# A change to a kernel

A Trainium2 kernel in raw Bass. Each change is traced through the code before it is run; then its result is given, and at the end why.

## The inputs

From the reference program:

~~~python
kernel_name = 'mk_xattn_ffn_d1_seqx_r2_0e7031'
~~~

The reference program's inputs, by name, type and shape:

~~~text
x: float32 [16, 256, 512]
ctx_1024: float32 [16, 256, 512]
L0_xattn_wq: float32 [512, 512]
L0_xattn_wk: float32 [512, 512]
L0_xattn_wv: float32 [512, 512]
L0_xattn_wo_w: float32 [512, 512]
L0_xattn_wo_b: float32 [512]
L0_ffn_W_in: float32 [512, 2048]
L0_ffn_b_in: float32 [2048]
L0_ffn_W_out: float32 [2048, 512]
L0_ffn_b_out: float32 [512]
~~~

## The kernel

This version passes the check below. Parts that the changes do not touch are left out, as marked.

~~~python
from contextlib import ExitStack
import numpy as np
import concourse.bass as bass
from concourse import mybir
ACT = mybir.ActivationFunctionType
ALU = mybir.AluOpType
AX_X = mybir.AxisListType.X
F32 = mybir.dt.float32
F32R = mybir.dt.float32r
BF16 = mybir.dt.bfloat16
F16 = mybir.dt.float16
I32 = mybir.dt.int32
ABSMAX = bass.bass_isa.ReduceOp.absmax
P = 128
NB, S, D = 16, 256, 512
H, DK = 16, 32
FF = 2048
TOK = NB * S
KC = D // P
NC4 = H // KC
WINDOW = 128
STACK = P // DK
MROW = 3 * DK
SLOTS = 8
HOT = DK + NC4 - 1
FC = FF // P
TT = 512
NT = TOK // TT
SUB = TT // P
KEPT = 2
SPILT = NT - KEPT
EPS = 1e-5
# ... lines 33 to 36 left out
MAGIC = 1.5 * 2.0 ** 23
NEG = float(np.finfo(np.float32).min)
# ... lines 39 to 43 left out
def constants():
# ... lines 45 to 48 left out
    lay = lambda a: np.ascontiguousarray(a.reshape(2, P, S).transpose(1, 0, 2).reshape(P, 2 * S).astype(np.float32))
    rope = np.stack([lay(cos), lay(sin)], 1)
    q, k = np.arange(S)[:, None], np.arange(S)[None, :]
    mask = folded(folded(np.where(np.abs(q - k) <= WINDOW, 0.0, NEG).astype(np.float32), 0), 1)
# ... lines 53 to 62 stand in the diff
    ctx_cols = ctx_d.rearrange("(c p) t -> p c t", p=P)
    x1_d = nc.dram_tensor("x1_scratch", [TOK, D], F32, kind="Internal").ap()
    x1_rows = x1_d.rearrange("(n s p) d -> n p s d", p=P, s=2)
    x1_tiles = x1_d.rearrange("(n u p) d -> n p u d", p=P, u=SUB)
# ... lines 67 to 71 left out
    with ExitStack() as ctx:
        def sem(name):
            return ctx.enter_context(nc.semaphore(name))
        def sb(name, shape, dt=F32, where=ctx):
            return where.enter_context(nc.sbuf_tensor(name, shape, dt))
        win_int = sb("win_int", [P, KC, FF], BF16)
        ident = sb("ident", [P, P])
        ident_b = sb("ident_b", [P, P], BF16)
        ln2_r = sb("ln2_r", [P, 2 * NB])
        ln2_b = sb("ln2_b", [P, 2 * NB])
        ymax = sb("ymax", [P, 2 * NB])
        win_amax = sb("win_amax", [P, FC])
        b_in = sb("b_in", [P, FC])
        tiny = sb("tiny", [P, 8])
        magic_c = sb("magic_c", [P, 1])
        ln2_mv = sb("ln2_mv", [P, 2 * NB, 2])
        pa = ExitStack()
        w_hi, w_lo = {}, {}
# ... lines 90 to 92 left out
        rope = sb("rope", [P, 2, 2, S], F32, pa)
        mask = sb("mask", [P, 3 * P], F32, pa)
        sel = sb("sel", [P, H], F32, pa)
# ... lines 96 to 102 left out
        t_hi = sb("t_hi", [P, KC, S], F32R, pa)
        t_lo = sb("t_lo", [P, KC, S], F32R, pa)
        ctx_raw = sb("ctx_raw", [P, KC, S], F32, pa)
        cT_hi = sb("cT_hi", [P, KC, S], F32R, pa)
# ... lines 107 to 112 stand in the diff
        roped = sb("roped", [P, KC, S], F32, pa)
        w_raw = sb("w_raw", [P, D], F32, pa)
        w_q = sb("w_q", [P, D], BF16, pa)
        row_max = sb("row_max", [P, 2, H], F32, pa)
        neg_max = sb("neg_max", [P, 2, P], F32, pa)
        den_r = neg_max[:].rearrange("p a q -> p (a q)")
# ... lines 119 to 124 left out
        veps2 = roped[:, 0, 0:2 * NB]
        nt_t2 = roped[:, 1, 0:2 * NB]
# ... lines 127 to 130 left out
        xq = sb("xq", [P, 2, SUB, D], F32, pb)
        wout_int = sb("wout_int", [P, FC, D], BF16, pb)
        h_kept = sb("h_kept", [P, KEPT * FC, TT], F32, pb)
        qT_hi = sb("qT_hi", [P, 2, KC, TT], BF16, pb)
        qT_lo = sb("qT_lo", [P, 2, KC, TT], BF16, pb)
# ... lines 136 to 141 left out
        g_scale = sb("g_scale", [P, FC], F32, pb)
        wout_amax = sb("wout_amax", [P, FC], F32, pb)
        wout_pow = sb("wout_pow", [P, FC], F32, pb)
        wout_man = sb("wout_man", [P, FC], F32, pb)
        wp_s = sb("wp_s", [P, 2, 4], F32, pb)
        h_int = sb("h_int", [P, 4, TT], F32, pb)
        g_hi = sb("g_hi", [P, 4, TT], F16, pb)
        g_lo = sb("g_lo", [P, 4, TT], F16, pb)
        o_out = sb("o_out", [P, 2, D], F32, pb)
        pb.close()
        bank = [ctx.enter_context(nc.psum_tensor(f"bank{i}", [P, 512], F32)) for i in range(8)]
        ring = bank[0:2]
        third = [bank[i] for i in (0, 1, 6, 0, 1, 6, 0, 1, 0, 1, 2, 0, 1, 2, 0, 1)]
        before = [max([m for m in range(n) if third[m] is third[n]], default=None) for n in range(H)]
        kv_bank = bank[2:4]
        q_bank = bank[4:6]
# ... lines 158 to 170 stand in the diff
        v_mm, o_mm, v_done = sem("v_mm"), sem("o_mm"), sem("v_done")
        qk_mm = {n: sem(n + "_mm") for n in ("q", "k")}
        rope_step = {n: sem(f"rope_{n}_step") for n in ("q", "k")}
        hi_done = {n: sem(n + "_hi_done") for n in ("q", "k")}
        lo_done = {n: sem(n + "_lo_done") for n in ("q", "k")}
        stacked = {n: [sem(f"{n}_stacked{i}") for i in range(NC4)] for n in ("q", "k")}
# ... lines 177 to 184 stand in the diff
        passed = sem("passed")
# ... lines 186 to 195 stand in the diff
        xc_b = sem("xc_b")
        hint_done, g_done, ghi_done, glo_done, y_mm, y_done = (
            sem(n) for n in ("hint_done", "g_done", "ghi_done", "glo_done", "y_mm", "y_done"))
        y_out = [sem(f"y_out{i}") for i in range(2)]
        ROPE_OPS = 6
        WQ_OPS = 7
# ... lines 202 to 207 stand in the diff
        def steps(e, step):
            step(0, 0, False, False, True, True)
            step(1, 1, False, True, True, True)
# ... lines 211 to 214 left out
        def wait(e, s, value):
            if isinstance(value, int) and value <= 0:
                return
            e.wait_ge(s, value)
        def chain(e, s, base, separate=False):
            n = [0]
            def link(ins):
                n[0] += 1
                ins.then_inc(s, 1)
                e.wait_ge(s, base + n[0])
                if separate:
                    apart(e)
            link.count = n
            return link
        def rsqrt_seed(dve, link, v, r):
            link(dve.tensor_scalar(r.bitcast(I32), v.bitcast(I32), 1, None, ALU.logical_shift_right))
            link(dve.tensor_scalar(r.bitcast(I32), r.bitcast(I32), -1.0, RSQRT_SEED, ALU.mult, ALU.add))
        def rsqrt(dve, link, v, r, tmp):
            for _ in range(3):
                link(dve.tensor_tensor(tmp, r, r, ALU.mult))
                link(dve.scalar_tensor_tensor(out=tmp, in0=tmp, scalar=-0.5, in1=v, op0=ALU.mult, op1=ALU.mult))
                link(dve.scalar_tensor_tensor(out=r, in0=tmp, scalar=1.5, in1=r, op0=ALU.add, op1=ALU.mult))
# ... lines 237 to 245 left out
        def _(sp):
# ... lines 247 to 277 left out
            def spread_shares(j):
                sp.wait_ge(den_done, j + 1)
                sp.dma_start(den_d.rearrange("m (i s) -> (m i) s", s=S), den_r).then_inc(den_out, 16)
                sp.wait_ge(den_out, 16 * (j + 1))
                rows = den_d.rearrange("m (o e) -> m o e", o=1).to_broadcast([P // NC4, NC4, NC4 * S])
                sp.dma_start(share, rows).then_inc(share_in, 16)
# ... lines 284 to 303 left out
            sp.wait_ge(w_lo_done, 3)
            sp.dma_start(weight_stage["wo"], wsrc["wo"]).then_inc(w_in["wo"], 16)
            def stack_part(n, i, r, part):
                sp.dma_start(STACKS[n][DK * r:DK * (r + 1), KC * i:KC * (i + 1)].bitcast(F32),
                             part[n][DK * i:DK * (i + 1)].bitcast(F32)).then_inc(stacked[n][i], 16)
# ... lines 309 to 321 left out
                stack_part("q", i, 2, part_lo)
            for i in range(2, NC4):
                stack_part("q", i, 0, part_hi)
# ... lines 325 to 330 stand in the diff
                    spread_shares(b - 1)
                if has_xt:
                    load_xln(b + 2)
# ... lines 334 to 353 left out
            for b in range(NB - 4, NB):
                if b == NB - 1:
                    sp.wait_ge(qk_mm["k"], 2 * NB)
# ... lines 357 to 363 stand in the diff
            sp.wait_ge(a_done, 4)
            sp.dma_start(b_out[:], t["b_out"]).then_inc(b_out_in, 16)
            def load_wout(j, par):
                wait(sp, wo_chain, WO_OPS * (j - 1))
# ... lines 368 to 372 left out
            def tile_b(n, par, spilt, more):
                load_wout(2 * n, 0)
                load_wout(2 * n + 1, 1)
                if spilt:
                    store_hidden(n)
                if more:
                    load_xq(n + 2, par)
# ... lines 380 to 419 left out
        def _(pe):
# ... lines 421 to 425 left out
            def x_transposes(j, s):
# ... lines 427 to 431 left out
                for c in range(KC):
                    mm = pe.transpose(q_bank[s][:, c * P:(c + 1) * P], x_ln[:, s, c * P:(c + 1) * P], ident[:])
                mm.then_inc(xt_mm, 1)
            def v_tile(j, s, chunks=range(KC)):
# ... lines 436 to 439 left out
                for c in chunks:
                    tok = slice(s * P, (s + 1) * P)
                    mm = split3(pv_bank[s][:], (cT_hi[:, c, tok], cT_lo[:, c, tok]),
# ... lines 443 to 445 left out
            def qk_tile(j, which, half):
# ... lines 447 to 461 left out
                for a in range(2):
                    e = slice((2 * half + a) * P, (2 * half + a + 1) * P)
                    for c in range(KC):
                        mm = split3(dst[:, a * S:(a + 1) * S], (w_hi[w][:, c, e], w_lo[w][:, c, e]),
                                    (src[0][:, c], src[1][:, c]), c == 0, c == KC - 1)
                mm.then_inc(qk_mm[which], 1)
            def o_products(j, has_proj):
                for s in range(2):
                    tok = slice(s * P, (s + 1) * P)
                    pe.wait_ge(ot_hi, 2 * j + s + 1)
                    pe.wait_ge(ot_lo, 2 * j + s + 1)
                    if s == 0:
                        pe.wait_ge(w_lo_done, 5)
                    if has_proj:
                        pe.wait_ge(rope_step["k"], ROPE_OPS * (j + 3))
                    else:
                        pe.wait_ge(res_done, 2 * j)
                    for c in range(KC):
                        parts = ((t_hi, "hi"), (t_hi, "lo"), (t_lo, "hi"))
                        for m, (part, w) in enumerate(parts):
                            mm = pe.matmul(kv_bank[s][:], part[:, c, tok], (w_hi if w == "hi" else w_lo)["wo"][:, c],
                                           start=c == 0 and m == 0, stop=c == KC - 1 and m == 2)
                            if c == KC - 1 and m == 2:
                                mm.then_inc(o_mm, 1)
                            yield
# ... lines 487 to 507 left out
            def scores_t(b, n, has_o, has_proj):
# ... lines 509 to 524 left out
                for kb in range(2):
                    mm = pe.matmul(third[n][:, kb * S:(kb + 1) * S], k_st[:, n, kb * P:(kb + 1) * P],
                                   q_st[:, n], start=True, stop=True)
                mm.then_inc(st_mm, 1)
            def weighted(b, par, i, kb):
# ... lines 530 to 536 left out
                for c in range(KC):
                    n = KC * i + c
                    mm = pe.matmul(pv_bank[i // 2][DK * c:DK * (c + 1), (i % 2) * S:(i % 2 + 1) * S],
# ... lines 540 to 542 left out
            def denominators(b, i, kb, has_proj):
# ... lines 544 to 548 left out
                for c in range(KC):
                    n = KC * i + c
                    mm = pe.matmul(den_bank[DK * c:DK * (c + 1), 0:S], one_hot, probs[:, n % SLOTS, kb],
# ... lines 552 to 559 left out
            def w_transposes(b, has_proj):
# ... lines 561 to 566 left out
                for c in range(KC):
                    mm = pe.transpose(dst[:, c * P:(c + 1) * P], w_q[:, c * P:(c + 1) * P], ident_b[:])
# ... lines 569 to 585 left out
            def step(b, par, has_c, has_o, has_proj, has_xt):
# ... lines 587 to 607 left out
                for n, count in enumerate((1, 2, 2, 3, 1, 1, 1, 0, 1, 1, 1, 0, 1, 1, 0, 0)):
                    scores_t(b, n, has_o, has_proj)
                    some(count)
                    if n in (7, 11, 15):
                        clump(b, par, n // KC - 1, has_proj)
                assert next(heavy, "none") == "none"
# ... lines 614 to 627 stand in the diff
                    for c in range(KC):
                        mm = pe.transpose(bank[4 + c][:, u * P:(u + 1) * P], xq[:, par, u, c * P:(c + 1) * P], ident[:])
                mm.then_inc(qt_mm, 1)
            def hidden_chunk(n, par, f):
                wait(pe, gelu_done, FC * n + f - 3)
                for c in range(KC):
                    if f == 0:
                        pe.wait_ge(qt_lo, KC * n + c + 1)
                    for part in (qT_hi, qT_lo):
# ... lines 637 to 649 stand in the diff
                tile_b(2 * i + 1, 1, True)
            for n in range(SPILT, NT):
# ... lines 652 to 672 stand in the diff
                act.wait_ge(rope_step[which], ROPE_OPS * (j + 1))
                for i in range(NC4):
                    wait(act, stacked[which][i], STAGED * j)
                act.copy(part_hi[which][:], src[:]).then_inc(hi_done[which], 1)
            def ctx_hi(j):
                act.wait_ge(ctx_in, 16 * (j + 1))
                wait(act, v_mm, 2 * j)
                act.copy(cT_hi[:], ctx_raw[:]).then_inc(c_hi, 1)
            def norm1(j):
                act.wait_ge(ln1_chain, LN1_OPS * (j + 1))
                for s in range(2):
                    act.activation(x_ln[:, s], x_ln[:, s], ACT.Identity, bias=nmr[:, s:s + 1],
                                   scale=rstd[:, s:s + 1]).then_inc(ln1_norm, 1)
            def lead(src, s, done):
                act.copy(t_hi[:, :, s * P:(s + 1) * P], src[s][:].rearrange("p (c t) -> p c t", c=KC)).then_inc(done, 1)
            def xt_lead(j, s):
                act.wait_ge(xt_mm, 2 * j + s + 1)
                lead(q_bank, s, xt_hi)
            def oT_copy(j, half):
                act.wait_ge(pv_mm, NC4 * j + 2 * (half + 1))
                if half == 0:
# ... lines 694 to 700 stand in the diff
                act.copy(t_hi[:, :, tok], oT[:, :, tok]).then_inc(ot_hi, 1)
            def v_copy(j, par, s):
                act.wait_ge(v_mm, 2 * j + s + 1)
                act.copy(v_sb[:, par, s], pv_bank[s][:].rearrange("p (h d) -> p h d", h=H)).then_inc(v_done, 1)
            def centre(j, s):
                act.wait_ge(ln2_chain, LN2_OPS * j + 3 * s + 2)
                if s == 0:
                    wait(act, dmax_done, 2 * j - 1)
                act.activation(rt[:, s].rearrange("p c t -> p (c t)"), x_res[:, s], ACT.Identity, bias=mv[:, 1, s, 0:1], scale=-1.0).then_inc(y2_done, 1)
# ... lines 710 to 713 left out
            def softmax_exp(b, n):
                act.wait_ge(st_mm, H * b + n + 1)
                if n % KC == 0:
# ... lines 717 to 722 stand in the diff
            def wk_hi(half):
                act.wait_ge(wk_in[half], 16)
                e = slice(half * S, (half + 1) * S)
                act.copy(w_hi["wk"][:, :, e], weight_stage["wk"][:, :, e]).then_inc(w_hi_done, 1)
# ... lines 727 to 734 left out
            act.wait_ge(ident_in, 32)
            act.copy(k_st[MROW:P], sel[MROW:P].rearrange("p (h o) -> p h o", o=1).to_broadcast([P - MROW, H, S])).then_inc(sel_done, 1)
# ... lines 737 to 742 left out
            def step(b, par, has_c, has_o, has_proj, has_xt):
# ... lines 744 to 756 left out
                max_copy(b, 0, slice(2, KC))
                for n in range(H):
                    softmax_exp(b, n)
                    if n == 4 and has_proj:
# ... lines 761 to 766 stand in the diff
                        centre(b - 1, 0)
                if has_o:
                    centre(b - 1, 1)
                oT_copy(b, 1)
                act.wait_ge(wt_mm, b + 1)
                act.copy(win_int[:, :, bass.ds(b * P, P)],
                         q_bank[0][:].bitcast(BF16)[:, 0:D].rearrange("p (c f) -> p c f", c=KC)).then_inc(wt_done, 1)
            steps(act, step)
            ot_lead(NB - 1, 0, False)
            ot_lead(NB - 1, 1, False)
            centre(NB - 1, 0)
            centre(NB - 1, 1)
# ... lines 779 to 785 stand in the diff
                    col = bass.ds(SUB * n + u, 1)
                    act.activation(xq[:, par, u], xq[:, par, u], ACT.Identity, bias=x_b[:, col],
                                   scale=x_a[:, col]).then_inc(z_done, 1)
            def lead(n, par):
                act.wait_ge(qt_mm, n + 1)
                for c in range(KC):
                    act.copy(qT_hi[:, par, c], bank[4 + c][:]).then_inc(qt_hi, 1)
            def tile_b(n, par, spilt, more):
                for f in range(FC):
                    act.wait_ge(h_mm, FC * n + f + 1)
                    if spilt:
                        if f < 4:
                            wait(act, h_out[f], 64 * n)
                            wait(act, hmax_done, FC * n + f - 3)
                        else:
                            act.wait_ge(h_out[f % 4], 64 * n + 16 * (f // 4))
                            act.wait_ge(hmax_done, FC * n + f - 3)
                        dst = h_ring[:, f % 4]
                    else:
                        dst = h_kept[:, (n - SPILT) * FC + f]
# ... lines 806 to 816 stand in the diff
                tile_b(2 * i, 0, True, True)
                tile_b(2 * i + 1, 1, True, True)
            for n in range(SPILT, NT):
                tile_b(n, n % 2, False, n + 1 < NT)
            act.wait_ge(cset, 4)
            def lead_c(i, f):
                act.wait_ge(g_done, FC * i + f + 1)
                if f >= 4:
                    act.wait_ge(y_mm, FC * i + f - 3)
                else:
                    wait(act, y_mm, FC * i + f - 3)
                act.copy(g_hi[:, f % 4], h_int[:, f % 4]).then_inc(ghi_done, 1)
            def scale_c(i, f, src, spilt):
                if spilt:
                    act.wait_ge(h_in[f % LOADS], 16 * (FC // LOADS) * src + 16 * (f // LOADS) + 16)
                wait(act, glo_done, FC * i + f - 3)
                wait(act, ghi_done, FC * i + f - 3)
# ... lines 834 to 845 stand in the diff
                tile_c(i, i, False, (i + 1, False) if i + 1 < KEPT else (0, True))
            with act.Fori(0, SPILT - 1) as i:
                tile_c(KEPT + i, i, True, (i + 1, True))
            tile_c(NT - 1, SPILT - 1, True, None)
        @block.vector
        def _(dve):
# ... lines 852 to 855 left out
            def ln1(j):
# ... lines 857 to 860 left out
                wait(dve, ln1_norm, 2 * j)
# ... lines 862 to 867 left out
            def ln2_moments(j, s):
                dve.wait_ge(res_done, 2 * j + s + 1)
                link = chain(dve, ln2_chain, LN2_OPS * j + 3 * s)
                moments(link, x_res, 1, s)
                link(dve.tensor_copy(ln2_mv[:, bass.ds(2 * j + s, 1)], mv[:, 1, s:s + 1]))
            def largest(j, s):
# ... lines 874 to 879 stand in the diff
                    dve.wait_ge(xres_b, 2 * (j + 1))
                dve.tensor_tensor(x_res[:, s], kv_bank[s][:], x_res[:, s], ALU.add).then_inc(res_done, 1)
            def row_maxima(b, n):
                dve.wait_ge(s_mm, H * b + n + 1)
# ... lines 884 to 888 left out
            def split_max(b):
                dve.wait_ge(max_done, 2 * H * (b + 1))
                dve.tensor_scalar(neg_max[:, :, MROW:MROW + H].bitcast(F32R), row_max[:], -1.0, None, ALU.mult).then_inc(msplit, 1)
                dve.wait_ge(msplit, 2 * b + 1)
                dve.scalar_tensor_tensor(out=neg_max[:, :, MROW + H:P].bitcast(F32R), in0=row_max[:], scalar=-1.0,
                                         in1=neg_max[:, :, MROW:MROW + H], op0=ALU.mult, op1=ALU.subtract).then_inc(msplit, 1)
            def rotate(j, which, half, dst=roped, first=False):
# ... lines 896 to 899 left out
                if half == 0:
                    dve.wait_ge(qk_mm[which], 2 * (j + 1))
                    if which == "k":
                        wait(dve, lo_done["q"], KC * j)
# ... lines 904 to 912 left out
            def rest(src, s, lead, count, done):
                dve.wait_ge(lead, count)
                tok = slice(s * P, (s + 1) * P)
                dve.tensor_tensor(t_lo[:, :, tok], src[s][:].rearrange("p (c t) -> p c t", c=KC),
                                  t_hi[:, :, tok].bitcast(F32), ALU.subtract).then_inc(done, 1)
            def xt_rest(j, s):
                rest(q_bank, s, xt_hi, 2 * j + s + 1, xt_lo)
            def invert(b):
                dve.wait_ge(den_mm, NC4 * (b + 1))
                dve.reciprocal(den_r, den_bank[:, 0:S]).then_inc(den_done, 1)
            def normalise(b, half):
                dve.wait_ge(oT_out, 2 * b + half + 1)
                dve.wait_ge(share_in, 16 * (b + 1))
                part = oT[:, 2 * half:2 * half + 2].rearrange("p i t -> p (i t)")
                dve.tensor_tensor(part, part, share[:, 2 * half * S:2 * (half + 1) * S], ALU.mult).then_inc(onorm, 1)
# ... lines 928 to 968 left out
            dve.wait_ge(rope_in, 16)
# ... lines 970 to 976 left out
            dve.wait_ge(c_in, 16 * TABLES)
            ln1(1)
            weight_lo(4, "wo")
            def step(b, par, has_c, has_o, has_proj, has_xt):
# ... lines 981 to 988 left out
                for n in range(H):
                    row_maxima(b, n)
                    if n % 2:
# ... lines 992 to 997 stand in the diff
                if has_o:
                    residual(b - 1, 0)
# ... lines 1000 to 1003 left out
                if has_o:
                    residual(b - 1, 1)
                    ln2_moments(b - 1, 1)
                    largest(b - 1, 0)
                    largest(b - 1, 1)
            steps(dve, step)
            def ot_rest(j, s):
# ... lines 1011 to 1019 stand in the diff
            ln2_moments(NB - 1, 0)
            largest(NB - 1, 0)
# ... lines 1022 to 1033 stand in the diff
            dve.wait_ge(a_done, 4)
            dve.tensor_reduce(tiny[:, 0:1], ymax[:], AX_X, ALU.max).then_inc(bset, 1)
            dve.wait_ge(bset_pool, 1)
            link = chain(dve, bset, 1)
# ... lines 1038 to 1047 stand in the diff
                    dve.tensor_scalar(xq[:, par, u], xq[:, par, u], MAGIC, MAGIC, ALU.add, ALU.subtract).then_inc(z_round, 1)
            def rest(n, par):
                for c in range(KC):
                    dve.wait_ge(qt_hi, KC * n + c + 1)
                    dve.tensor_tensor(qT_lo[:, par, c], bank[4 + c][:], qT_hi[:, par, c], ALU.subtract).then_inc(qt_lo, 1)
            def quantise_wout(j, par):
                link = chain(dve, wo_chain, WO_OPS * j)
                col = bass.ds(j, 1)
# ... lines 1056 to 1060 left out
                link(dve.tensor_scalar(s[:, 3:4], s[:, 2:3], 127.0, None, ALU.mult))
                link(dve.tensor_scalar(wout_amax[:, col], s[:, 1:2], 1.0 / 127.0, None, ALU.mult))
                link(dve.tensor_scalar(wout_pow[:, col].bitcast(I32), wout_amax[:, col].bitcast(I32), 0x7F800000, None, ALU.bitwise_and))
                link(dve.tensor_scalar(wo_raw[:, par], wo_raw[:, par], s[:, 3:4], MAGIC, ALU.mult, ALU.add))
# ... lines 1065 to 1070 stand in the diff
                    src = h_ring[:, f % 4] if spilt else h_kept[:, (n - SPILT) * FC + f]
                    dve.tensor_reduce(hmax[:, bass.ds(FC * n + f, 1)], src, AX_X, ALU.max,
                                      apply_absolute_value=True).then_inc(hmax_done, 1)
                    if f == 5 and more:
                        round_tile(n + 1, 1 - par)
                    if f == 7:
# ... lines 1077 to 1086 stand in the diff
                tile_b(2 * i, 0, True, True)
                tile_b(2 * i + 1, 1, True, True)
            for n in range(SPILT, NT):
                tile_b(n, n % 2, False, n + 1 < NT)
            dve.wait_ge(hmax_done, FC * NT)
            dve.tensor_reduce(tiny[:, 0:1], hmax[:], AX_X, ALU.max).then_inc(cset, 1)
            dve.wait_ge(cset_pool, 1)
            link = chain(dve, cset, 1)
            link(dve.tensor_scalar(tiny[:, 2:3], tiny[:, 1:2], QMIN, None, ALU.max))
# ... lines 1096 to 1111 stand in the diff
                else:
                    dve.wait_ge(y_out[u % 2], 32 * i + 16)
                dve.scalar_tensor_tensor(out=o_out[:, u % 2], in0=bank[4 * par + u][:], scalar=tiny[:, 6:7],
                                         in1=xq[:, par, u], op0=ALU.mult, op1=ALU.add).then_inc(y_done, 1)
            def tile_c(i, par, has_last, has_next):
                for f in range(FC):
                    if f + 1 < FC:
                        integers(i, f + 1)
                    elif has_next:
                        integers(i + 1, 0)
                    dve.wait_ge(ghi_done, FC * i + f + 1)
                    dve.tensor_tensor(g_lo[:, f % 4], h_int[:, f % 4], g_hi[:, f % 4], ALU.subtract).then_inc(glo_done, 1)
                    if f in (2, 4, 6, 8) and has_last:
                        result(i - 1, 1 - par, f // 2 - 1)
# ... lines 1126 to 1136 left out
        def _(pool):
# ... lines 1138 to 1147 left out
            def ot_rest(j, s):
                pool.wait_ge(ot_hi, 2 * j + s + 1)
                tok = slice(s * P, (s + 1) * P)
# ... lines 1151 to 1221 left out
~~~

## The check

Each version is built for the chip and then run in the instruction-level simulator with its race detector on. The run must end, and the outputs must be finite and agree with the reference within bounds. A version can fail by a data race, a semaphore race, a deadlock, NaN or inf, wrong values, a read of memory that it has not written, or a refusal by the build. The simulator fills memory that was never written with NaN and refuses most reads of bytes that still belong to an earlier tile. The race detector takes semaphore waits and drains, with what follows from them, as order. Queue order serves between TensorE's matmuls and transposes, except in the row-tile case below; on another engine it does not order a compute instruction's write after an earlier compute instruction's read, whatever the distance. It also counts as data races, when nothing orders them, two engines on one PSUM bank and 32-partition quadrant, reads included; two matmuls from different row tiles of one tiling mode into one bank and quadrant; and two Pool instructions in which different Q7 cores both read or both write the same 16 partitions, the cores being counted from each operand's start partition. A wait on an engine's compute instruction covers its earlier compute instructions. Most reads of SBUF or PSUM bytes last written under another tensor's name are refused, padding included.

## Change 1, to the kernel above

~~~diff
--- before.py
+++ after.py
@@ -53,10 +53,12 @@
     assert not mask[:P, :P].any() and not mask[P:, P:].any()
     mask = np.concatenate([mask[P:], mask[:P, P:]], 1)
     hot = np.tile((np.arange(HOT) % NC4 == NC4 - 1).astype(np.float32), (P, 1))
+    row, col = np.arange(P)[:, None], np.arange(P)[None, :]
+    pick = np.stack([row == DK * (col // DK) + i for i in range(NC4)], 1).astype(np.float32)
     sel = np.zeros((P, H), np.float32)
     for h in range(H):
         sel[MROW + h, h] = sel[MROW + H + h, h] = 1.0
-    return {"c_rope": rope, "c_mask": mask, "c_sel": sel, "c_hot": hot, "c_ident": np.eye(P, dtype=np.float32)}
+    return {"c_rope": rope, "c_mask": mask, "c_sel": sel, "c_hot": hot, "c_pick": pick, "c_ident": np.eye(P, dtype=np.float32)}
 def build(nc, t):
     x_d, ctx_d, out_d = t["x"], t["ctxT"], t["out"]
     x_rows = x_d.rearrange("(n s p) d -> n p s d", p=P, s=2)
@@ -107,6 +109,7 @@
         cT_lo = sb("cT_lo", [P, KC, S], F32R, pa)
         oT = sb("oT", [P, NC4, S], F32, pa)
         hot = sb("hot", [P, HOT], F32, pa)
+        pick = sb("pick", [P, NC4, P], F32, pa)
         x_ln = sb("x_ln", [P, 2, D], F32, pa)
         x_res = sb("x_res", [P, 2, D], F32, pa)
         rt = sb("rt", [P, 2, 2, S], F32, pa)
@@ -158,13 +161,14 @@
         pv_bank = bank[6:8]
         den_bank = q_bank[1]
         share = probs[:, 0:2].rearrange("p n k q -> p (n k q)")
-        c_in, rope_in, ident_in, b_out_in = sem("c_in"), sem("rope_in"), sem("ident_in"), sem("b_out_in")
+        c_in, rope_in, ident_in, pick_in, b_out_in = (sem(n) for n in ("c_in", "rope_in", "ident_in", "pick_in", "b_out_in"))
         w_in = {n: sem("in_" + n) for n in ("wk", "wq", "wv", "wo")}
         wk_in = [w_in["wk"], sem("in_wk_second")]
         w_hi_done, w_lo_done, const_done, sel_done = sem("w_hi_done"), sem("w_lo_done"), sem("const_done"), sem("sel_done")
         ctx_in, xln_in, xres_in, win_in, x1_out = (sem(n) for n in ("ctx_in", "xln_in", "xres_in", "win_in", "x1_out"))
         ln1_chain, ln1_norm = sem("ln1_chain"), sem("ln1_norm")
-        ln2_chain, y2_done, dmax_done, ln2_end = sem("ln2_chain"), sem("y2_done"), sem("dmax_done"), sem("ln2_end")
+        ln2_chain, y2_done, dmax_done = sem("ln2_chain"), sem("y2_done"), sem("dmax_done")
+        ln2_first, ln2_end = sem("ln2_first"), sem("ln2_end")
         xt_mm, xt_hi, xt_lo = sem("xt_mm"), sem("xt_hi"), sem("xt_lo")
         ot_hi, ot_lo = sem("ot_hi"), sem("ot_lo")
         c_hi, c_lo = sem("c_hi"), sem("c_lo")
@@ -177,8 +181,8 @@
         max_stacked = [sem(f"max_stacked{i}") for i in range(1, NC4)]
         s_mm, max_done, msplit, mT_mm, mT_done = (sem(n) for n in ("s_mm", "max_done", "msplit", "mT_mm", "mT_done"))
         st_mm, exp_done, p_ready, pv_mm = sem("st_mm"), sem("exp_done"), sem("p_ready"), sem("pv_mm")
-        den_mm, den_done, den_out, share_in, oT_out, onorm = (
-            sem(n) for n in ("den_mm", "den_done", "den_out", "share_in", "oT_out", "onorm"))
+        den_mm, den_done, den_out, share_in, share_mm, oT_out, onorm = (
+            sem(n) for n in ("den_mm", "den_done", "den_out", "share_in", "share_mm", "oT_out", "onorm"))
         xres_b, res_done = sem("xres_b"), sem("res_done")
         wq_chain, wt_mm, wt_done = sem("wq_chain"), sem("wt_mm"), sem("wt_done")
         a_done = sem("a_done")
@@ -186,10 +190,11 @@
         b_in_sem = [sem(f"xq_in{i}") for i in range(2)]
         wo_raw_in = [sem(f"wo_raw_in{i}") for i in range(2)]
         bset, bset_pool = sem("bset"), sem("bset_pool")
-        z_done, z_round, qt_mm, qt_hi, qt_lo = (sem(n) for n in ("z_done", "z_round", "qt_mm", "qt_hi", "qt_lo"))
+        z_done, z_round, z_magic, z_magic_act, qt_mm, qt_hi, qt_lo = (
+            sem(n) for n in ("z_done", "z_round", "z_magic", "z_magic_act", "qt_mm", "qt_hi", "qt_lo"))
         h_mm, gelu_done, hmax_done = sem("h_mm"), sem("gelu_done"), sem("hmax_done")
         h_out = [sem(f"h_out{i}") for i in range(4)]
-        wo_chain = sem("wo_chain")
+        wo_chain, man_done = sem("wo_chain"), sem("man_done")
         cset, cset_pool = sem("cset"), sem("cset_pool")
         h_in = [sem(f"h_in{i}") for i in range(LOADS)]
         xc_in = [sem(f"xc_in{i}") for i in range(2)]
@@ -202,6 +207,7 @@
         WO_OPS = 8
         AHEAD = 2
         LN2_OPS = 6
+        FIRST_OPS = 13
         MAX_COPIES = 2
         STAGED = 16 * (STACK - 1)
         STACKS = {"k": k_st, "q": q_st}
@@ -325,6 +331,7 @@
                 stack_part("q", i, 1, part_hi)
                 stack_part("q", i, 2, part_lo)
             load_ctx(2)
+            sp.dma_start(pick[:], t["c_pick"]).then_inc(pick_in, 16)
             def step(b, has_o, has_proj, has_xt, has_next):
                 if has_o:
                     load_xres(b - 1)
@@ -357,7 +364,6 @@
                     load_xq(0, 0)
                     load_xq(1, 1)
                 step(b, True, b + 1 < NB, b + 2 < NB, b + 3 < NB)
-            spread_shares(NB - 1)
             load_xres(NB - 1)
             store_x1(NB - 1)
             sp.wait_ge(x1_out, 16 * NB)
@@ -614,14 +620,47 @@
                 w_transposes(b, has_proj)
                 clump(b, par, NC4 - 1, has_proj)
             steps(pe, step)
-            for _ in o_products(NB - 1, False):
-                pass
+            def last_shares():
+                pe.wait_ge(pick_in, 16)
+                pe.wait_ge(exp_done, H * NB)
+                for s in range(2):
+                    pe.wait_ge(den_done, NB + s)
+                    for i in range(NC4):
+                        mm = pe.matmul(ring[s][:, i * P:(i + 1) * P], pick[:, i], den_r[:, s * P:(s + 1) * P],
+                                       start=True, stop=True)
+                    mm.then_inc(share_mm, 1)
+            def last_products():
+                j = NB - 1
+                pe.wait_ge(w_lo_done, 5)
+                pe.wait_ge(res_done, 2 * j)
+                for s in range(2):
+                    tok = slice(s * P, (s + 1) * P)
+                    pe.wait_ge(ot_hi, 2 * j + s + 1)
+                    for c in range(KC):
+                        for w in (w_hi, w_lo):
+                            pe.matmul(kv_bank[s][:], t_hi[:, c, tok], w["wo"][:, c], start=c == 0 and w is w_hi, stop=False)
+                    pe.wait_ge(ot_lo, 2 * j + s + 1)
+                    for c in range(KC):
+                        mm = pe.matmul(kv_bank[s][:], t_lo[:, c, tok], w_hi["wo"][:, c], start=False, stop=c == KC - 1)
+                    mm.then_inc(o_mm, 1)
+            last_shares()
+            last_products()
+            def first_tile():
+                pe.wait_ge(z_done, SUB)
+                pe.wait_ge(wt_done, NB)
+                pe.wait_ge(oT_out, 2 * NB)
+                pe.wait_ge(den_done, NB + 1)
+                for u in range(SUB):
+                    for c in range(KC):
+                        mm = pe.transpose(bank[4 + c][:, u * P:(u + 1) * P], xq[:, 0, u, c * P:(c + 1) * P], ident[:])
+                mm.then_inc(qt_mm, 1)
+            first_tile()
             pe.wait_ge(res_done, 2 * NB)
             pe.drain().then_inc(a_done, 1)
             pe.wait_ge(a_done, 4)
             def q_transposes(n, par):
                 for u in range(SUB):
-                    pe.wait_ge(z_round, SUB * n + u + 1)
+                    pe.wait_ge(z_round, SUB * n + u + 1 - SUB)
                     if u == 0:
                         wait(pe, qt_lo, KC * n)
                         wait(pe, qt_hi, KC * n)
@@ -637,13 +676,24 @@
                         mm = pe.matmul(bank[f % 4][:], win_int[:, c, f * P:(f + 1) * P], part[:, par, c],
                                        start=c == 0 and part is qT_hi, stop=c == KC - 1 and part is qT_lo)
                 mm.then_inc(h_mm, 1)
-            def tile_b(n, par, more):
-                for f in range(FC):
+            def first_chunks():
+                for c in range(KC):
+                    pe.wait_ge(qt_hi, c + 1)
+                    for f in range(4):
+                        pe.matmul(bank[f][:], win_int[:, c, f * P:(f + 1) * P], qT_hi[:, 0, c], start=c == 0, stop=False)
+                for f in range(4):
+                    for c in range(KC):
+                        if f == 0:
+                            pe.wait_ge(qt_lo, c + 1)
+                        mm = pe.matmul(bank[f][:], win_int[:, c, f * P:(f + 1) * P], qT_lo[:, 0, c], start=False, stop=c == KC - 1)
+                    mm.then_inc(h_mm, 1)
+            def tile_b(n, par, more, begun=0):
+                for f in range(begun, FC):
                     hidden_chunk(n, par, f)
                     if f == 9 and more:
                         q_transposes(n + 1, 1 - par)
-            q_transposes(0, 0)
-            tile_b(0, 0, True)
+            first_chunks()
+            tile_b(0, 0, True, 4)
             tile_b(1, 1, True)
             with pe.Fori(1, SPILT // 2) as i:
                 tile_b(2 * i, 0, True)
@@ -652,21 +702,45 @@
                 tile_b(n, n % 2, n + 1 < NT)
             pe.wait_ge(wo_chain, WO_OPS * FC)
             pe.wait_ge(gelu_done, FC * NT)
-            def tile_c(i, par):
-                wait(pe, y_done, SUB * (i - 1))
-                for f in range(FC):
+            def tile_c(i, par, opening=False, closing=False):
+                def product(f, u, part):
+                    return pe.matmul(bank[4 * par + u][:], part[:, f % 4, u * P:(u + 1) * P], wout_int[:, f],
+                                     start=f == 0 and part is g_hi, stop=f == FC - 1 and part is g_lo)
+                def both(f):
                     pe.wait_ge(ghi_done, FC * i + f + 1)
                     pe.wait_ge(glo_done, FC * i + f + 1)
-                    for u in range(SUB):
-                        for part in (g_hi, g_lo):
-                            mm = pe.matmul(bank[4 * par + u][:], part[:, f % 4, u * P:(u + 1) * P], wout_int[:, f],
-                                           start=f == 0 and part is g_hi, stop=f == FC - 1 and part is g_lo)
+                wait(pe, y_done, SUB * (i - 1))
+                for f in range(FC - 4 if closing else FC):
+                    if opening and f == 0:
+                        pe.wait_ge(ghi_done, 1)
+                        for u in range(SUB):
+                            product(f, u, g_hi)
+                        pe.wait_ge(glo_done, 1)
+                        for u in range(SUB):
+                            mm = product(f, u, g_lo)
+                    else:
+                        both(f)
+                        for u in range(SUB):
+                            product(f, u, g_hi)
+                            mm = product(f, u, g_lo)
                     mm.then_inc(y_mm, 1)
-            tile_c(0, 0)
+                if closing:
+                    for group, chunks in (((0, 1), range(FC - 4, FC - 1)), ((0, 1), range(FC - 1, FC)), ((2, 3), range(FC - 4, FC))):
+                        for u in group:
+                            for f in chunks:
+                                if u == 0:
+                                    both(f)
+                                product(f, u, g_hi)
+                                mm = product(f, u, g_lo)
+                            if chunks[-1] == FC - 1:
+                                mm.then_inc(y_mm, 1)
+            tile_c(0, 0, opening=True)
             tile_c(1, 1)
-            with pe.Fori(1, NT // 2) as i:
+            with pe.Fori(1, NT // 2 - 1) as i:
                 tile_c(2 * i, 0)
                 tile_c(2 * i + 1, 1)
+            tile_c(NT - 2, 0)
+            tile_c(NT - 1, 1, closing=True)
         @block.scalar
         def _(act):
             def split_hi(which, j, src=roped):
@@ -694,7 +768,7 @@
                     wait(act, ot_lo, 2 * j)
                 act.copy(oT[:, 2 * half:2 * half + 2].rearrange("p i t -> p (i t)"), pv_bank[half][:]).then_inc(oT_out, 1)
             def ot_lead(j, s, has_q):
-                act.wait_ge(onorm, 2 * (j + 1))
+                act.wait_ge(onorm, 2 * (j + 1) if j < NB - 1 else 2 * j + s + 1)
                 if s == 0 and has_q:
                     act.wait_ge(qk_mm["q"], 2 * (j + 3))
                 tok = slice(s * P, (s + 1) * P)
@@ -717,6 +791,11 @@
                     wait(act, den_mm, NC4 * b + n // KC - 1)
                 act.activation(probs[:, n % SLOTS].rearrange("p k q -> p (k q)"), third[n][:], ACT.Exp,
                                scale=SCORE_SCALE).then_inc(exp_done, 1)
+            def first_tile(u):
+                act.wait_ge(b_in_sem[0], 16)
+                act.wait_ge(ln2_first, FIRST_OPS)
+                act.activation(xq[:, 0, u], xq[:, 0, u], ACT.Identity, bias=ln2_b[:, u:u + 1],
+                               scale=ln2_r[:, u:u + 1]).then_inc(z_done, 1)
             def weight_hi(n):
                 act.wait_ge(w_in[n], 16)
                 act.copy(w_hi[n][:], weight_stage[n]).then_inc(w_hi_done, 1)
@@ -761,6 +840,8 @@
                         split_hi("q", b + 1)
                     if n == 8 and has_xt:
                         ctx_hi(b + 2)
+                    if n in (8, 9, 10, 11) and not has_proj:
+                        first_tile(n - 8)
                     if n == 12:
                         oT_copy(b, 0)
                     if n == 13 and has_o:
@@ -779,7 +860,7 @@
             act.wait_ge(y2_done, 2 * NB)
             act.drain().then_inc(a_done, 1)
             act.wait_ge(a_done, 4)
-            act.wait_ge(bset, 7)
+            act.wait_ge(bset, 4)
             def scale_tile(n, par):
                 act.wait_ge(b_in_sem[par], 8 * n + (16 if par == 0 else 8))
                 for u in range(SUB):
@@ -806,11 +887,16 @@
                     act.activation(dst, bank[f % 4][:], ACT.Gelu, bias=b_in[:, f:f + 1],
                                    scale=g_scale[:, f:f + 1]).then_inc(gelu_done, 1)
                     if f == 4 and more:
+                        if par == 0:
+                            wait(act, bset, 8)
                         scale_tile(n + 1, 1 - par)
                     if f == 11 and more:
                         lead(n + 1, 1 - par)
-            scale_tile(0, 0)
-            lead(0, 0)
+            act.wait_ge(qt_mm, 1)
+            for c in range(KC):
+                act.activation(qT_hi[:, 0, c], bank[4 + c][:], ACT.Identity, scale=tiny[:, 4:5]).then_inc(qt_hi, 1)
+            act.activation(h_int[:, KC - 1], bank[4 + KC - 1][:], ACT.Identity, bias=magic_c[:], scale=tiny[:, 4:5]).then_inc(z_magic_act, 1)
+            act.wait_ge(bset, 6)
             tile_b(0, 0, True, True)
             tile_b(1, 1, True, True)
             with act.Fori(1, SPILT // 2) as i:
@@ -834,12 +920,16 @@
                 chunk = h_ring[:, f % LOADS] if spilt else h_kept[:, FC * src + f]
                 act.activation(h_int[:, f % 4], chunk, ACT.Identity, bias=magic_c[:], scale=tiny[:, 5:6]).then_inc(hint_done, 1)
             def tile_c(i, src, spilt, following):
+                opening = isinstance(i, int) and i == 0
                 for f in range(FC):
+                    if opening:
+                        lead_c(i, f)
                     if f + AHEAD < FC:
                         scale_c(i, f + AHEAD, src, spilt)
                     elif following:
                         scale_c(i + 1, f + AHEAD - FC, *following)
-                    lead_c(i, f)
+                    if not opening:
+                        lead_c(i, f)
             for f in range(AHEAD):
                 scale_c(0, f, 0, False)
             for i in range(KEPT):
@@ -874,6 +964,19 @@
                 dve.wait_ge(y2_done, 2 * j + s + 1)
                 dve.tensor_reduce(dmax[:, bass.ds(2 * j + s, 1)], rt[:, s].rearrange("p c t -> p (c t)"), AX_X, ALU.max,
                                   apply_absolute_value=True).then_inc(dmax_done, 1)
+            def ln2_scales(link, cols):
+                v, r, tmp = veps2[:, cols], ln2_r[:, cols], nt_t2[:, cols]
+                link(dve.tensor_scalar(v, ln2_mv[:, cols, 1], EPS, None, ALU.add))
+                rsqrt_seed(dve, link, v, r)
+                yield
+                rsqrt(dve, link, v, r, tmp)
+                link(dve.scalar_tensor_tensor(out=ln2_b[:, cols], in0=ln2_mv[:, cols, 0], scalar=-1.0,
+                                              in1=r, op0=ALU.mult, op1=ALU.mult))
+            def first_tile():
+                link = chain(dve, ln2_first, 0)
+                for _ in ln2_scales(link, slice(0, SUB)):
+                    pass
+                assert link.count[0] == FIRST_OPS
             def residual(j, s):
                 dve.wait_ge(o_mm, 2 * j + s + 1)
                 if s == 0:
@@ -992,6 +1095,8 @@
                         for work in between[n // 2]:
                             work()
                 split_max(b)
+                if not has_proj:
+                    first_tile()
                 if has_proj:
                     rotate(b + 1, "q", 0)
                     rotate(b + 1, "q", 1)
@@ -1011,9 +1116,15 @@
                 dve.wait_ge(ot_hi, 2 * j + s + 1)
                 tok = slice(s * P, (s + 1) * P)
                 dve.tensor_tensor(t_lo[:, :, tok], oT[:, :, tok], t_hi[:, :, tok].bitcast(F32), ALU.subtract).then_inc(ot_lo, 1)
-            invert(NB - 1)
-            normalise(NB - 1, 0)
-            normalise(NB - 1, 1)
+            dve.wait_ge(den_mm, NC4 * NB)
+            for s in range(2):
+                tok = slice(s * P, (s + 1) * P)
+                dve.reciprocal(den_r[:, tok], den_bank[:, tok]).then_inc(den_done, 1)
+            dve.wait_ge(oT_out, 2 * NB)
+            for s in range(2):
+                tok = slice(s * P, (s + 1) * P)
+                dve.wait_ge(share_mm, s + 1)
+                dve.tensor_tensor(oT[:, :, tok], oT[:, :, tok], ring[s][:].rearrange("p (i t) -> p i t", i=NC4), ALU.mult).then_inc(onorm, 1)
             ot_rest(NB - 1, 0)
             ot_rest(NB - 1, 1)
             residual(NB - 1, 0)
@@ -1022,12 +1133,8 @@
             residual(NB - 1, 1)
             ln2_moments(NB - 1, 1)
             link = chain(dve, ln2_end, 0)
-            link(dve.tensor_scalar(veps2, ln2_mv[:, :, 1], EPS, None, ALU.add))
-            rsqrt_seed(dve, link, veps2, ln2_r[:])
-            largest(NB - 1, 1)
-            rsqrt(dve, link, veps2, ln2_r[:], nt_t2)
-            link(dve.scalar_tensor_tensor(out=ln2_b[:], in0=ln2_mv[:, :, 0], scalar=-1.0,
-                                          in1=ln2_r[:], op0=ALU.mult, op1=ALU.mult))
+            for _ in ln2_scales(link, slice(SUB, 2 * NB)):
+                largest(NB - 1, 1)
             dve.wait_ge(dmax_done, 2 * NB)
             link(dve.tensor_tensor(ymax[:], dmax[:], ln2_r[:], ALU.mult))
             dve.drain().then_inc(a_done, 1)
@@ -1038,10 +1145,21 @@
             link(dve.tensor_scalar(tiny[:, 2:3], tiny[:, 1:2], QMIN, None, ALU.max))
             link(dve.reciprocal(tiny[:, 3:4], tiny[:, 2:3]))
             link(dve.tensor_scalar(tiny[:, 4:5], tiny[:, 3:4], 32767.0, None, ALU.mult))
+            dve.wait_ge(qt_mm, 1)
+            for c in range(KC):
+                if c < KC - 1:
+                    dve.tensor_scalar(h_int[:, c], bank[4 + c][:], tiny[:, 4:5], MAGIC, ALU.mult, ALU.add).then_inc(z_magic, 1)
+                    dve.wait_ge(z_magic, c + 1)
+                else:
+                    dve.wait_ge(z_magic_act, 1)
+                dve.wait_ge(qt_hi, c + 1)
+                dve.scalar_tensor_tensor(out=qT_lo[:, 0, c], in0=h_int[:, c], scalar=MAGIC, in1=qT_hi[:, 0, c],
+                                         op0=ALU.subtract, op1=ALU.subtract).then_inc(qt_lo, 1)
+                if c == 1:
+                    link(dve.tensor_scalar(tiny[:, 6:7], tiny[:, 2:3], 1.0 / 32767.0, 1.0 / 127.0, ALU.mult, ALU.mult))
+                    link(dve.tensor_scalar(g_scale[:], win_amax[:], tiny[:, 6:7], None, ALU.mult))
             link(dve.tensor_scalar(x_a[:], ln2_r[:], tiny[:, 4:5], None, ALU.mult))
             link(dve.tensor_scalar(x_b[:], ln2_b[:], tiny[:, 4:5], None, ALU.mult))
-            link(dve.tensor_scalar(tiny[:, 6:7], tiny[:, 2:3], 1.0 / 32767.0, 1.0 / 127.0, ALU.mult, ALU.mult))
-            dve.tensor_scalar(g_scale[:], win_amax[:], tiny[:, 6:7], None, ALU.mult).then_inc(bset, 1)
             def round_tile(n, par):
                 for u in range(SUB):
                     dve.wait_ge(z_done, SUB * n + u + 1)
@@ -1065,6 +1183,11 @@
                 link(dve.tensor_scalar(wout_int[:, bass.ds(j, 1)].rearrange("p o d -> p (o d)"), wo_raw[:, par], MAGIC,
                                        wout_pow[:, col], ALU.subtract, ALU.mult))
                 assert link.count[0] == WO_OPS
+            def mantissas():
+                link = chain(dve, man_done, 0)
+                link(dve.tensor_scalar(wout_man[:].bitcast(I32), wout_amax[:].bitcast(I32), 0x007FFFFF, 0x3F800000,
+                                       ALU.bitwise_and, ALU.bitwise_or))
+                link(dve.tensor_scalar(wout_man[:], wout_man[:], 0.5, None, ALU.mult))
             def tile_b(n, par, spilt, more):
                 for f in range(FC):
                     dve.wait_ge(gelu_done, FC * n + f + 1)
@@ -1077,10 +1200,10 @@
                         quantise_wout(2 * n, 0)
                     if f == 11 and more:
                         rest(n + 1, 1 - par)
-                    if f == 14:
+                    if f == (14 if more else 10):
                         quantise_wout(2 * n + 1, 1)
-            round_tile(0, 0)
-            rest(0, 0)
+                        if not more:
+                            mantissas()
             tile_b(0, 0, True, True)
             tile_b(1, 1, True, True)
             with dve.Fori(1, SPILT // 2) as i:
@@ -1096,16 +1219,16 @@
             link(dve.reciprocal(tiny[:, 3:4], tiny[:, 2:3]))
             link(dve.tensor_scalar(tiny[:, 5:6], tiny[:, 3:4], 32767.0, None, ALU.mult))
             link(dve.tensor_scalar(tiny[:, 6:7], tiny[:, 2:3], 2.0 / 32767.0, None, ALU.mult))
-            link(dve.tensor_scalar(wout_man[:].bitcast(I32), wout_amax[:].bitcast(I32), 0x007FFFFF, 0x3F800000,
-                                   ALU.bitwise_and, ALU.bitwise_or))
-            link(dve.tensor_scalar(wout_man[:], wout_man[:], 0.5, None, ALU.mult))
             def integers(i, f):
                 dve.wait_ge(hint_done, FC * i + f + 1)
                 dve.tensor_scalar(h_int[:, f % 4], h_int[:, f % 4], MAGIC, wout_man[:, f:f + 1],
                                   ALU.subtract, ALU.mult).then_inc(g_done, 1)
             def result(i, par, u):
+                if isinstance(i, int) and i == NT - 1:
+                    dve.wait_ge(y_mm, FC * (i + 1) - SUB + u + 1)
+                elif u == 0:
+                    dve.wait_ge(y_mm, FC * (i + 1))
                 if u == 0:
-                    dve.wait_ge(y_mm, FC * (i + 1))
                     dve.wait_ge(xc_b, SUB * (i + 1))
                 if u < 2:
                     wait(dve, y_out[u], 32 * i)
~~~

### Trace

1. Hunks in order.
- Constants: `c_pick` [128,4,128]; `pick` in `pa`, 2 KiB per partition.
- Semaphores: `pick_in`, `ln2_first`, `share_mm`, `z_magic`, `z_magic_act`, `man_done`; `FIRST_OPS = 13`.
- SP: loads `pick`; drops `spread_shares(NB - 1)`.
- PE: `last_shares` (banks 0, 1), `last_products` (banks 2, 3), `first_tile` (banks 4-7, reads `xq[:, 0]`); `z_round` wait lowered by 4; `first_chunks` (banks 0-3); `tile_c` opening and closing.
- ACT: `ot_lead` wait; `first_tile` on `xq[:, 0, u]`; `bset` waits 4, 6, 8; `qT_hi[:, 0]`, `h_int[:, 3]` from banks 4-7; `lead_c` first in tile 0.
- DVE: `ln2_scales`, `first_tile` (`roped` views, `ln2_r`, `ln2_b`); split reciprocal; normalise from `ring`; `h_int`, `qT_lo`; `bset` links reordered; `mantissas`; `result` waits.

2. `ln2_scales` links: 1 + 2 + 9 + 1 = 13, equal to `FIRST_OPS`. Columns 0-3 of `ln2_mv` come from batches 0 and 1. The tail call covers columns 4-31 and runs `largest(15, 1)` once, at the single `yield`. All 32 columns of `ln2_r` are written before `ymax`.

3. Does DVE `first_tile` overwrite `roped` under a reader? It runs at b = 15, after `row_maxima(15, n)`, which waits `s_mm`. The last `split_hi` and rest of `roped` feed the stacks those matmuls consume; the matmuls' `stacked` waits are left out. The printed lines show no later reader.

4. ACT `first_tile(u)` at n = 8..11 of b = 15 waits `b_in_sem[0] >= 16`; SP issues `load_xq(0, 0)` at the start of step 15, behind `qk_mm["k"] >= 32`. It also waits `ln2_first >= 13`, reached right after `split_max(15)`, which precedes ACT's exponentials through `max_copy`. No cycle results. `z_done` reaches 4, so `scale_tile(1)` gives 5..8, matching `round_tile(1)` at 4n+u+1.

5. `last_shares`. `den_done` is 15 after `invert(14)`; the two reciprocals make 16 and 17, and PE waits `NB + s` = 16, 17. Banks 0 and 1 were last read by the exponentials, covered by `exp_done >= 256`. `row_maxima` reads precede the reciprocal on DVE, so `den_done` covers them. Each matmul is `start=True, stop=True` into its own 128 columns; by the Trainium skill, PSUM — Partial Sum Buffer, a first matmul clears bits and not data, so earlier blocks survive. Values: out[m, t] = `den_r[32*(m//32)+i, t]`. In `spread_shares`, partition p receives row m = p//4 of `den_d`, that is `den_r` partitions 4m..4m+3, at column block i. For p = 32c that is partition 32c+i, the same row; `hot` has period 4, so other m hold copies. Both operands are plain fp32 SBUF. `den_r` rows are reciprocals of positive sums, so zeros in `pick` multiply finite numbers.

6. Does the reciprocal race with the DMA that reads `den_r` for batch 14? `normalise(14)` waits `share_in`, issued after `den_out`, earlier on DVE. The removed `spread_shares(15)` fed only the removed `normalise(15)`. DVE normalise of s waits `share_mm >= s+1` and `oT_out >= 32`, with one PSUM input. `onorm` becomes 31, 32; `ot_lead(15, s)` waits 30+s+1. Token halves of `oT` are disjoint.

7. `last_products`: bank 2+s starts once at c = 0 with `w_hi`, stops on the last `t_lo` product; three terms as before. `ot_hi`, `ot_lo` waits are 31, 32; `o_mm` becomes 31, 32. `res_done >= 30` frees both banks.

8. PE `first_tile` writes banks 4-7. Bank 4: ACT's `win_int` copy, `wt_done >= 16`. Bank 5: the reciprocals, `den_done >= 17`. Banks 6, 7: `oT_out >= 32`. `xq[:, 0]`: `z_done >= 4`. `qt_mm` becomes 1.

9. `bset` by hand: reduce 1; links `tiny[2]` 2, `tiny[3]` 3, `tiny[4]` 4, `tiny[6]` 5, `g_scale` 6, `x_a` 7, `x_b` 8. ACT waits 4 before using `tiny[:, 4:5]`, 6 before the Gelu, 8 before `scale_tile(1)`. Later `par == 1` calls follow on the same queue.

10. Do ACT and DVE meet on banks 4-7 in tile 0? ACT: `wait_ge(bset, 4)`, `wait_ge(qt_mm, 1)`, then `act.activation(qT_hi[:, 0, c], bank[4 + c][:], ...)` for c = 0..3. DVE: the `tiny[:, 4:5]` link (bset 4), `wait_ge(qt_mm, 1)`, then at c = 0 `dve.tensor_scalar(h_int[:, c], bank[4 + c][:], ...)`. The line `dve.wait_ge(qt_hi, c + 1)` stands after that read and guards only the `scalar_tensor_tensor`.
- c = 0: DVE reads bank 4 having waited on `qt_mm` only. ACT reads bank 4 having waited on `bset >= 4` and `qt_mm`. Neither wait is on the other's read: `bset` 4 precedes DVE's read, and `qt_hi` is waited afterwards.
- c = 1: DVE has seen `qt_hi >= 1`, covering ACT's bank 4 read only; ACT's bank 5 read is unordered with DVE's.
- c = 2: the same for bank 6 with `qt_hi >= 2`.
- c = 3: ACT alone reads bank 7, twice; DVE waits `z_magic_act`.
In the other direction ACT waits on no `z_magic` or `qt_lo` before these reads; its next DVE wait is `bset >= 6`, after all five activations. The ACT lines from `a_done` to this loop are printed in full. The replaced `rest(0, 0)` waited `qt_hi` before reading the bank. All 128 partitions are read by both engines. The check counts two engines on one bank and quadrant as a race, reads included, and the same PSUM page reports a collision for a ScalarE read with a VectorE read. This is a data race on bank 4, then 5 and 6.

11. Is `xq` legal to write before `a_done`? It lives in `pb`; the unchanged `load_xq(0, 0)` already fills it in step 15. Which `pa` bytes it shares depends on allocation lines left out, and `pick` shifts later `pa` tensors by 2 KiB. The printed lines do not settle this. `pick` itself is loaded after `load_ctx(2)`; any staging alias over those bytes is likewise left out.

12. `first_chunks`: four groups in four separate banks, after `a_done >= 4`. `h_mm` becomes 1..4; chunk 4 waits `gelu_done >= 1`. `z_round` without tile 0: `round_tile(1)` gives 1..4, and `q_transposes(1)` waits 4+u+1-4. That transpose overwrites bank 7 after ACT's `h_int` read: chunk 9 waits `gelu_done >= 6`, a later ACT instruction. `qT_lo` = round(z·s) − hi keeps the integer sum. `h_int` reuse in `scale_c` follows `cset`.

13. Phase C closing. `y_mm` before the last tile is 112; f = 0..11 give 124; increments then come at u = 0, 1, 2, 3: 125..128. `result(7, ·, u)` waits 128−4+u+1, a match, each on its own bank. `lead_c(7, f)` waits at most 112+15−3 = 124. Chunks 12..15 occupy slots 0..3 and are not rewritten. The opening order `scale(0), scale(1), lead(0), scale(2), lead(1)` finds `g_done` from `integers(0, f)`, which needs only earlier `hint_done`. `mantissas` follows the last linked `quantise_wout(15)`, whose `wo_raw` load needs only `wo_chain` counts already passed.

14. Weighing. Counts, waits and values close in steps 2-9, 12 and 13. Step 11 stays open on unseen allocation lines and would be met earlier if real. Step 10 is certain on every schedule, since no semaphore links the two reads. The forecast is a race report on PSUM bank 4 between ACT's `qT_hi` activation and DVE's `h_int` `tensor_scalar`, at the start of phase B.

Verdict before the run: it fails with a data race (chance of passing: 5 in 100).

### Result

The version failed with a data race.

~~~text
PsumBankConflict: PSUM bank conflict (core 0): DVE READ(bank4) and the earlier Activation READ(bank4) both use PSUM bank 4, partitions 0-31, and nothing orders them: the earlier instruction is Activation instruction #555 and engine DVE is only synchronized with Activation instructions through #554.
Prior Instruction I-10995 : ACT Activation wait:S[qt_mm]>=1 out=[dt.bfloat16@qT_hi_set:[[4096, 128], [1, 512]]] in=[dt.float32@bank4_set:[[512, 128], [1, 512]], 0, dt.float32@tiny_set+4:[[8, 128], [1, 1]], 0] func=ActivationFunctionType.Identity  update:S[qt_hi]++1
Current Instruction I-15059 : DVE TensorScalarPtr wait:S[qt_mm]>=1 out=[dt.float32@h_int_set:[[2048, 128], [1, 512]]] in=[dt.float32@bank4_set:[[512, 128], [1, 512]], dt.float32@tiny_set+4:[[8, 128], [1, 1]], 12582912] op0=AluOpType.mult reverse0=False op1=AluOpType.add reverse1=False apply_transpose=False is_tensor_scalar_addr=False is_scalar_tensor_tensor=False is_tensor_tensor_scan=False negate_second_output=False  update:S[z_magic]++1
~~~

## Trying a fix

Step 10 already found this fault: the message's Activation #555 is the c = 0 `qT_hi` read of bank 4, and DVE's `h_int` read waits `qt_mm` but not `qt_hi`, so #555 is not covered. A repair must put the `qt_hi` wait before DVE's reads of banks 4, 5 and 6.

~~~diff
--- before.py
+++ after.py
@@ -1148,4 +1148,5 @@
             dve.wait_ge(qt_mm, 1)
             for c in range(KC):
+                dve.wait_ge(qt_hi, c + 1)
                 if c < KC - 1:
                     dve.tensor_scalar(h_int[:, c], bank[4 + c][:], tiny[:, 4:5], MAGIC, ALU.mult, ALU.add).then_inc(z_magic, 1)
@@ -1153,5 +1154,4 @@
                 else:
                     dve.wait_ge(z_magic_act, 1)
-                dve.wait_ge(qt_hi, c + 1)
                 dve.scalar_tensor_tensor(out=qT_lo[:, 0, c], in0=h_int[:, c], scalar=MAGIC, in1=qT_hi[:, 0, c],
                                          op0=ALU.subtract, op1=ALU.subtract).then_inc(qt_lo, 1)
~~~

With `qt_hi >= c + 1` first, ACT has finished bank 4 + c before DVE reads it, and ACT goes on only to higher banks; bank 7 is read by ACT alone. No count changes. ACT's five activations need only `bset >= 4` and `qt_mm >= 1`, both already met without `qt_lo`, so no cycle forms. The remaining risk is a hidden fault in left-out lines, such as `xq` sharing bytes with `pa` tensors. Chance of passing: 80 in 100.

The patched version passed the check.

The run confirms the order on banks 4, 5 and 6 in the simulator; the patched version was not run on a chip. The patch cures the fault and gives up the overlap of the two reads of one bank. "A repair must put the `qt_hi` wait" is too strong: an ACT wait on `z_magic` would order them too.

## Why change 1 failed

The rule is the check's: two engines on one PSUM bank and quadrant race, reads included. The Trainium skill, PSUM — Partial Sum Buffer, agrees: a ScalarE read overlapping a VectorE read raises `PSUM_COLLISION`, and colliding readers mostly get wrong data. A chip would be harmed whenever the reads overlap. Before the change, `rest(0, 0)` waited on `qt_hi` before it read each bank.

The trace in hindsight. Step 10 decided it. One reason in step 7 is short: `res_done >= 30` alone does not free bank 2, because `third[10]` and `third[13]` are that bank, so ACT's exponentials of batch 15 read it too. What covers those reads is `pe.wait_ge(exp_done, H * NB)` in `last_shares`, earlier on the same queue, so no fault follows. The `bset` values 4, 6 and 8 (step 9), the 13 links (step 2) and the `y_mm` values 124 to 128 (step 13) recount correctly.

Steps 3 and 11 rested on left-out lines (the `stacked` waits, the allocation order). Step 4 leaned on the unprinted `max_copy`, and step 5 on the unprinted shape of `den_d` and the `one_hot` slice. The patched version keeps all of these lines and passed, so in the simulator the doubts over the bytes of `xq` and `pick` and the reuse of `roped` are settled.

To carry over. When a change lets two engines use the same PSUM bank and 32-partition quadrant, even if both only read, check that a wait, direct or through another engine, puts one engine's access after the other's. It must stand before that access, and not only before a later instruction that merely consumes the other's SBUF output. A shared wait on the producing matmul does not order the two readers.
